# A change to a kernel

A Trainium2 kernel in raw Bass. Each change is traced through the code before it is run; then its result is given, and at the end why.

## The inputs

From the reference program:

~~~python
kernel_name = 'mk_xattn_ffn_d1_seqx_r8_8c0a59'
~~~

The reference program's inputs, by name, type and shape:

~~~text
x: float32 [32, 64, 128]
ctx_1024: float32 [32, 64, 128]
L0_xattn_Wq: float32 [128, 128]
L0_ffn_gate_W: float32 [128, 8]
L0_ffn_W1: float32 [8, 128, 256]
L0_ffn_b1: float32 [8, 256]
L0_ffn_W2: float32 [8, 256, 128]
L0_ffn_b2: float32 [8, 128]
~~~

## The kernel

This version passes the check below. Parts that the changes do not touch are left out, as marked.

~~~python
import concourse.bass as bass
from concourse import mybir
from contextlib import ExitStack
fp32 = mybir.dt.float32
fp16 = mybir.dt.float16
i32 = mybir.dt.int32
ALU = mybir.AluOpType
ACT = mybir.ActivationFunctionType
AX = mybir.AxisListType
class Chain:
    def __init__(self, engine, semaphore, base=0):
        self.engine, self.semaphore, self.base, self.count = engine, semaphore, base, 0
    def mark(self, instruction):
        instruction.then_inc(self.semaphore, 1)
        self.count += 1
    def wait(self):
        self.engine.wait_ge(self.semaphore, self.base + self.count)
    def link(self, instruction, meanwhile=None):
        self.mark(instruction)
        if meanwhile:
            meanwhile()
        self.wait()
def xattn_moe(nc, x, ctx, wq, gate_w, w1, b1, w2, b2, out):
    P = 128
    BATCH, SEQ, D = x.shape
    E, _, HID = w1.shape
    TOKENS = BATCH * SEQ
    TILES = TOKENS // P
    TG = 4
    GROUPS = TILES // TG
    GT = TG * P
    C = HID // P
    EPS = 1e-5
    SCALE = float(D) ** -0.5
    MASKED = 1e30
    SX, SW, SH = 16.0, 64.0, 16.0
# ... lines 37 to 41 left out
    PAIRS = E // 2
    NB2 = 3 * 32
    x_v = x.rearrange("b s d -> (b s) d").rearrange("(t p) d -> p t d", p=P)
    ctx_v = ctx.rearrange("b s d -> (b s) d").rearrange("(t p) d -> p t d", p=P)
# ... lines 46 to 53 left out
    with stack:
        def sb(name, shape, dt=fp32):
            return stack.enter_context(nc.sbuf_tensor(name, shape, dt))
        def bank(name):
            return stack.enter_context(nc.psum_tensor(name, [P, 512], fp32))
# ... lines 59 to 65 stand in the diff
        b2_rows = sb("b2_rows", [NB2, D])
        w1_sb = sb("w1_sb", [P, E, HID])
        w2_sb = sb("w2_sb", [P, E, C, D])
        ident = sb("ident", [P, P])
        ident16 = sb("ident16", [P, P], fp16)
        mask = sb("mask", [P, P])
# ... lines 72 to 77 stand in the diff
        w1_hi = sb("w1_hi", [P, E, HID], fp16)
        w1_lo = sb("w1_lo", [P, E, HID], fp16)
        w2_hi = sb("w2_hi", [P, E, C, D], fp16)
        w2_lo = sb("w2_lo", [P, E, C, D], fp16)
        gate_hi = sb("gate_hi", [P, E], fp16)
        gate_lo = sb("gate_lo", [P, E], fp16)
        b2_cat = sb("b2_cat", [NB2, D], fp16)
# ... lines 85 to 101 stand in the diff
        var2 = sb("var2", [P, TG])
        rstd2 = sb("rstd2", [P, TG])
        xf = sb("xf", [P, TG, D])
# ... lines 105 to 120 left out
        x_hi = sb("x_hi", [P, GROUPS, GT], fp16)
        x_lo = sb("x_lo", [P, GROUPS, GT], fp16)
        h = sb("h", [P, HB, GT])
        h_hi = sb("h_hi", [P, HB, GT], fp16)
        h_lo = sb("h_lo", [P, HB, GT], fp16)
        acc = sb("acc", [P, TILES, D])
# ... lines 127 to 157 stand in the diff
        logits_ps, below_ready, gate_exp_ready = sem("logits_ps"), sem("below_ready"), sem("gate_exp_ready")
        cat_ready, catT_ps, catT_ready, b2_ps, b2_added = (
# ... lines 160 to 178 stand in the diff
                    step()
        def over(ap, n):
            return ap.unsqueeze(2).broadcast_to([P, TG, n])
# ... lines 182 to 188 stand in the diff
                sp.dma_start(w2_sb[:, e, :, :].rearrange("p e c n -> p (e c) n"),
                             w2_v[:, 2 * p * C:(2 * p + 2) * C, :]).then_inc(w2_in[p], 16)
            weights(0)
            sp.dma_start(x_sb[:, TG:, :], x_v[:, TG:, :]).then_inc(x_in[1], 16)
            sp.dma_start(gate_sb[:, :], gate_w).then_inc(small_in, 16)
# ... lines 194 to 212 stand in the diff
                sp.dma_start(out_v[:, i:i + 2, :], acc[:, i:i + 2, :]).then_inc(out_done, 16)
            sp.wait_ge(out_done, 16 * (GROUPS - 1 + TG // 2))
        @block.tensor
        def _(pe):
            def transposes(bank, src, ts, ready, wait=lambda t: None):
# ... lines 218 to 249 stand in the diff
            def logit_product(a):
                pe.wait_ge(xlo_ready, (a + 1) * TG)
                for t in range(TG):
                    o = psC[:, t * E:(t + 1) * E]
# ... lines 254 to 256 left out
                    last = nc.tensor.matmul(o, lo, gate_hi[:, :], start=False, stop=True)
                last.then_inc(logits_ps, 1)
            cat_ps = psD[0:NB2, 0:TG * P // 2].bitcast(fp16).rearrange("p (t n) -> p t n", n=P)
            def cat_transposes(g):
                pe.wait_ge(cat_ready, g + 1)
                for t in range(TG):
                    last = nc.tensor.transpose(cat_ps[:, t, :], weight_cat[:, t, :], ident16[:, :])
                last.then_inc(catT_ps, 1)
            def b2_product(g):
                pe.wait_ge(catT_ready, g + 1)
                for t in range(TG):
                    last = nc.tensor.matmul(tiles(psD)[:, t, :], weight_catT[:, t, :], b2_cat[:, :],
                                            start=True, stop=True)
                last.then_inc(b2_ps, 1)
            def hidden_product(g, e):
# ... lines 272 to 274 left out
                pe.wait_ge(w1lo_ready, e // 2 + 1)
                for c in range(C):
# ... lines 277 to 280 left out
                    if e == 0 and c == 0:
                        pe.wait_ge(xlo_ready, (g + 1) * TG)
                    nc.tensor.matmul(psH[c][:, :], w1_hi[:, e, w], x_lo[:, g, :], start=False,
                                     stop=True).then_inc(z_ps, 1)
            def output_product(g, e):
# ... lines 286 to 288 left out
                if split:
                    pe.wait_ge(w2lo_ready, e // 2 + 1)
                else:
                    pe.wait_ge(w2_in[e // 2], 16)
                pe.wait_ge(h_ready, (n + 1) * C)
                pe.wait_ge(y_used, n + 1)
                last_expert = n_is_last(g, e)
                def add_product(t, hidden, weights, start, stop):
                    o = LAST_BANKS[t][:, 0:D] if last_expert else tiles(psY[i])[:, t, :]
                    for c in range(C):
                        last = nc.tensor.matmul(o, hidden[:, C * i + c, t * P:(t + 1) * P], weights[:, e, c, :],
                                                start=start and c == 0, stop=stop and c == C - 1)
                    if stop and (last_expert or t == TG - 1):
                        last.then_inc(y_ps, 1)
                for t in range(TG):
# ... lines 304 to 306 left out
                    else:
                        add_product(t, h, w2_sb, True, True)
                if split:
                    pe.wait_ge(hlo_ready, splits(g, e))
                    pe.wait_ge(hlo0_ready, splits(g, e))
                    for t in range(TG):
# ... lines 313 to 331 stand in the diff
                        hidden_product(g, e + 1)
                    elif attention:
                        hidden_product(g + 1, 0)
                    run(steps, 2 * e)
                    output_product(g, e)
                    run(steps, 2 * e + 1)
            pe.wait_ge(warm_zero, 1)
            for _ in range(WARM_UP):
# ... lines 340 to 374 stand in the diff
            for g in range(0, GROUPS - 1):
                group(g, True)
            group(GROUPS - 1, False)
        @block.scalar
        def _(act):
            def copy(dst, src, ready, scale=1.0):
                nc.scalar.activation(dst, src, ACT.Copy, scale=scale).then_inc(ready, 1)
            def evacuate(dst, bank, ps, ready, scale=1.0):
                def step(a, ts, banks):
                    act.wait_ge(ps, a * TG + ts[-1] + 1)
                    v = slice(ts[0], ts[-1] + 1)
# ... lines 386 to 396 stand in the diff
                    nc.scalar.activation(probs[:, t, :], neg_s[:, t, :], ACT.Exp, bias=neg_max[:, t:t + 1],
                                         scale=-1.0, accum_out=row_sum[:, t:t + 1]).then_inc(probs_ready, 1)
            def x_hi_part(a, ts, banks):
                act.wait_ge(xfT_ps, a * TG + ts[-1] + 1)
                cols = slice(ts[0] * P, (ts[-1] + 1) * P)
                nc.scalar.activation(x_hi[:, a, cols], banks["xfT"][:, cols], ACT.Copy,
                                     scale=SX).then_inc(xhi_ready, len(ts))
# ... lines 404 to 410 left out
            def hidden_relu(g, e):
                n = g * E + e
                for c in range(C):
                    act.wait_ge(z_ps, n * C + c + 1)
                    scale = SH / (SX * SW) if is_split(g, e) else 1.0
                    bias = b1T[:, int(is_split(g, e)), e * C + c:e * C + c + 1]
                    if is_split(g, e):
                        nc.scalar.activation(h_hi[:, C * (e % 2) + c, :], psH[c][:, :], ACT.Relu, bias=bias, scale=scale)
                    nc.scalar.activation(h[:, C * (e % 2) + c, :], psH[c][:, :], ACT.Relu, bias=bias,
                                         scale=scale).then_inc(h_ready, 1)
            def group(g, attention):
                a = g + 1
# ... lines 423 to 432 stand in the diff
                        hidden_relu(g, e + 1)
                    elif attention:
                        hidden_relu(g + 1, 0)
                    run(steps, 2 * e)
                    run(steps, 2 * e + 1)
            act.dma_start(wq_sb[:, :], wq).then_inc(wq_in, 16)
            def w1_hi_part(p):
                act.wait_ge(w1_in[p], 16)
                copy(w1_hi[:, 2 * p:2 * p + 2, :], w1_sb[:, 2 * p:2 * p + 2, :], w1hi_ready, scale=SW)
            def w2_hi_part(p):
# ... lines 443 to 464 stand in the diff
            hidden_relu(0, 0)
            gate_exps(0)
            w1_hi_part(3)
            w2_hi_part(3)
            for g in range(0, GROUPS - 1):
                group(g, True)
            group(GROUPS - 1, False)
        @block.gpsimd
        def _(pool):
            nc.gpsimd.memset(ident[:, :], 0.0).then_inc(const_zero, 1)
            nc.gpsimd.memset(ident16[:, :], 0.0).then_inc(const_zero, 1)
            nc.gpsimd.memset(mask[:, :], 0.0).then_inc(const_zero, 1)
# ... lines 477 to 484 left out
            nc.gpsimd.memset(mask[SEQ:P, 0:SEQ], MASKED).then_inc(const_zero, 1)
# ... lines 486 to 493 left out
            def attention_rstd(a, ts):
                v = slice(ts[0], ts[-1] + 1)
                pool.wait_ge(var2_ready, a * TG + ts[-1] + 1)
                nc.gpsimd.tensor_tensor(rstd2[:, v], var2[:, v], half[:, v], ALU.pow).then_inc(rstd2_ready, len(ts))
# ... lines 498 to 511 stand in the diff
                                        ALU.add).then_inc(base_ready, 1)
            def hidden_lo0(g, e):
                if is_split(g, e):
                    i = C * (e % 2)
# ... lines 516 to 526 stand in the diff
                    elif attention:
# ... lines 528 to 552 stand in the diff
                return nc.vector.bn_stats(stats[:, t, :], x_sb[:, t, :])
            def mean_and_var(t0, t1, chain):
                for t in range(t0, t1):
# ... lines 556 to 570 stand in the diff
                v = slice(ts[0], ts[-1] + 1)
                dve.wait_ge(probs_ready, a * TG + ts[-1] + 1)
                chain.mark(nc.vector.reciprocal(inv_sum[:, v], row_sum[:, v]))
            def residual_and_norm(a, ts, banks, chain):
                v = slice(ts[0], ts[-1] + 1)
                chain.wait()
                dve.wait_ge(attn_ps, a * TG + ts[-1] + 1)
                for t in ts:
                    last = nc.vector.scalar_tensor_tensor(
                        out=x1[:, t, :], in0=tiles(banks["attn"])[:, t, :], scalar=inv_sum[:, t:t + 1],
                        in1=x_sb[:, a * TG + t, :], op0=ALU.mult, op1=ALU.add)
                last.then_inc(x1_ready, len(ts))
                dve.wait_ge(x1_ready, a * TG + ts[-1] + 1)
                for t in ts:
                    last = nc.vector.bn_stats(stats2[:, t, :], x1[:, t, :])
                chain.link(last)
                for t in ts:
                    last = nc.vector.bn_aggr(mv2[:, t, :], stats2[:, t, :])
                chain.link(last)
                nc.vector.tensor_scalar(var2[:, v], mv2[:, v, 1], EPS, None, ALU.add).then_inc(var2_ready, len(ts))
            def second_norm(a, ts):
                for t in ts:
                    dve.wait_ge(rstd2_ready, a * TG + t + 1)
                    nc.vector.tensor_scalar(xf[:, t, :], x1[:, t, :], mv2[:, t, 0:1], rstd2[:, t:t + 1],
                                            ALU.subtract, ALU.mult).then_inc(xf_ready, 1)
            def x_lo_part(a, ts, banks):
                dve.wait_ge(xhi_ready, a * TG + ts[-1] + 1)
                cols = slice(ts[0] * P, (ts[-1] + 1) * P)
                nc.vector.scalar_tensor_tensor(out=x_lo[:, a, cols], in0=banks["xfT"][:, cols], scalar=SX,
                                               in1=x_hi[:, a, cols], op0=ALU.mult,
                                               op1=ALU.subtract).then_inc(xlo_ready, len(ts))
            first, second = top8[:, :, 0], top8[:, :, 1]
            TT = nc.vector.tensor_tensor
            def gate_top(a, chain):
# ... lines 605 to 607 left out
                for t in range(TG):
                    last = nc.vector.max(top8[:, t, :], logits[:, t, :])
                chain.link(last)
                TT(below[:, :, :], logits[:, :, :], over(first, E), ALU.subtract).then_inc(below_ready, 1)
# ... lines 612 to 624 left out
            def gate_weights(a, chain):
# ... lines 626 to 637 left out
                nc.vector.scalar_tensor_tensor(out=weight_cat[:, :, 32:32 + E], in0=weight[:, :, :], scalar=SX,
                                               in1=weight_cat[:, :, 0:E], op0=ALU.mult,
                                               op1=ALU.subtract).then_inc(cat_ready, 1)
                dve.wait_ge(cat_ready, a + 1)
            def hidden_lo(g, e):
                if is_split(g, e):
                    i = C * (e % 2) + 1
                    dve.wait_ge(h_ready, (g * E + e + 1) * C)
                    nc.vector.tensor_tensor(h_lo[:, i, :], h[:, i, :], h_hi[:, i, :],
                                            ALU.subtract).then_inc(hlo_ready, 1)
            def add_expert(g, e):
# ... lines 649 to 654 left out
                for t in range(TG):
# ... lines 656 to 660 left out
                    last = nc.vector.scalar_tensor_tensor(out=o, in0=y, scalar=weight_y[:, t, e:e + 1], in1=o,
                                                          op0=ALU.mult, op1=ALU.add)
                    if n_is_last(g, e):
                        last.then_inc(y_used, 1)
                if not n_is_last(g, e):
                    last.then_inc(y_used, 1)
            def add_b2(g):
# ... lines 668 to 670 left out
                nc.vector.scalar_tensor_tensor(out=o, in0=tiles(psD), scalar=1.0 / (SX * SW), in1=o,
                                               op0=ALU.mult, op1=ALU.add).then_inc(b2_added, 1)
                dve.wait_ge(b2_added, g + 1)
            LINKS = 2 + 14
            def group(g, attention, chain):
                a = g + 1
                steps = [(B2_ADD, lambda: add_b2(g))]
                if attention:
                    banks = LOOP_BANKS
                    steps += [(MAX, lambda: mask_and_max(a, ALL, banks)),
                              (RESIDUAL, lambda: invert_sums(a, ALL, chain)), (RESIDUAL, lambda: residual_and_norm(a, ALL, banks, chain)),
                              (NORM2, lambda: second_norm(a, ALL)), (X_LO, lambda: x_lo_part(a, ALL, banks)),
                              (GATE_TOP, lambda: gate_top(a, chain))]
                gate_choice(g, chain, [lambda: hidden_lo(g, 1), None, None, None])
                gate_weights(g, chain)
                for e in range(E):
                    if 0 < e < E - 1:
                        hidden_lo(g, e + 1)
                    elif e and attention:
                        hidden_lo(g + 1, 0)
                    run(steps, 2 * e)
                    add_expert(g, e)
                    run(steps, 2 * e + 1)
# ... lines 694 to 707 stand in the diff
                nc.vector.scalar_tensor_tensor(out=w1_lo[w], in0=w1_sb[w], scalar=SW, in1=w1_hi[w],
                                               op0=ALU.mult, op1=ALU.subtract).then_inc(w1lo_ready, 1)
            def w2_lo_part(p):
                dve.wait_ge(w2hi_ready, p + 1)
                w = (slice(None), slice(2 * p, 2 * p + 2), slice(None), slice(None))
                nc.vector.scalar_tensor_tensor(out=w2_lo[w], in0=w2_sb[w], scalar=SW, in1=w2_hi[w],
                                               op0=ALU.mult, op1=ALU.subtract).then_inc(w2lo_ready, 1)
            def small_parts():
                dve.wait_ge(small_in, 16 * 5)
                dve.wait_ge(const_ready, 4)
                nc.vector.tensor_scalar(gate_hi[:, :], gate_sb[:, :], SW, None, ALU.mult)
                rows = [slice(32 * q, 32 * q + E) for q in range(3)]
                for r in rows:
                    last = nc.vector.tensor_scalar(b2_cat[r, :], b2_rows[r, :], SW, None, ALU.mult)
                last.then_inc(small_hi, 1)
                dve.wait_ge(small_hi, 1)
                nc.vector.scalar_tensor_tensor(out=gate_lo[:, :], in0=gate_sb[:, :], scalar=SW, in1=gate_hi[:, :],
                                               op0=ALU.mult, op1=ALU.subtract)
# ... lines 726 to 754 stand in the diff
                w1_lo_part(p)
                w2_lo_part(p)
            LINKS_BEFORE = chain.count
            for g in range(0, GROUPS - 1):
                inner = Chain(dve, dve_chain, LINKS_BEFORE + g * LINKS)
                group(g, True, inner)
# ... lines 761 to 781 left out
~~~

## The check

Each version is built for the chip and then run in the instruction-level simulator with its race detector on. The run must end, and the outputs must be finite and agree with the reference within bounds. A version can fail by a data race, a semaphore race, a deadlock, NaN or inf, wrong values, a read of memory that it has not written, or a refusal by the build. The simulator fills memory that was never written with NaN and refuses most reads of bytes that still belong to an earlier tile.

## Change 1, to the kernel above

~~~diff
--- before.py
+++ after.py
@@ -59,7 +59,7 @@
         def sem(name):
             return stack.enter_context(nc.semaphore(name))
         x_sb = sb("x_sb", [P, TILES, D])
-        ctx_sb = sb("ctx_sb", [P, TG, D])
+        ctx_sb = sb("ctx_sb", [P, TILES, D])
         wq_sb = sb("wq_sb", [P, D])
         gate_sb = sb("gate_sb", [P, E])
         b1_rows = sb("b1_rows", [E * C, P])
@@ -72,6 +72,9 @@
         restart = sb("restart", [P, TG, E])
         half = sb("half", [P, TILES])
         warm = sb("warm", [P, 4 * P], fp16)
+        wq_stats = sb("wq_stats", [P, 6])
+        wq_mv = sb("wq_mv", [P, 2])
+        wq_c = sb("wq_c", [P, D])
         gram = sb("gram", [P, D])
         wqT = sb("wqT", [P, D])
         b1T = sb("b1T", [P, 2, E * C])
@@ -85,17 +88,16 @@
         stats = sb("stats", [P, TILES, 6])
         mv = sb("mv", [P, TILES, 2])
         rstd = sb("rstd", [P, TILES])
-        xn = sb("xn", [P, TG, D])
-        xnT = sb("xnT", [P, TG, P])
+        xT = sb("xT", [P, TG, P])
         ctxT = sb("ctxT", [P, TG, P])
-        gT = sb("gT", [P, TG, P])
+        keysT = sb("keysT", [P, TG, P])
+        values = sb("values", [P, TG, D])
         neg_s = sb("neg_s", [P, TG, P])
         neg_max = sb("neg_max", [P, TG])
         probs = sb("probs", [P, TG, P])
         row_sum = sb("row_sum", [P, TG])
         inv_sum = sb("inv_sum", [P, TG])
         probsT = sb("probsT", [P, TG, P])
-        uT = sb("uT", [P, TG, P])
         x1 = sb("x1", [P, TG, D])
         stats2 = sb("stats2", [P, TG, 6])
         mv2 = sb("mv2", [P, TG, 2])
@@ -127,31 +129,34 @@
         psA, psB, psC, psD = (bank(f"ps{c}") for c in "ABCD")
         psH = [bank(f"psH{i}") for i in range(2)]
         psY = [bank(f"psY{i}") for i in range(2)]
-        LOOP_BANKS = {"xnT": psA, "ctxT": psB, "gT": psC, "scores": psA, "probsT": psB, "uT": psC, "attn": psA,
+        LOOP_BANKS = {"xT": psA, "ctxT": psB, "keysT": psC, "values": psB, "scores": psA, "probsT": psB, "attn": psA,
                       "xfT": psB}
-        own = [(psH[0], psH[1]), (psC, psD), (psA, psB), (psY[0], psY[1])]
-        HEAD_BANKS = [{"xnT": i, "ctxT": j, "gT": j, "scores": i, "probsT": j, "uT": i, "attn": j, "xfT": i}
-                      for i, j in own]
+        HEAD_BANKS = [{"ctxT": p, "xT": q, "keysT": r, "values": p, "scores": q, "probsT": r, "attn": s, "xfT": s}
+                      for p, q, r, s in ((psH[0], psH[1], psC, psD), (psY[0], psY[1], psA, psB))]
         LAST_BANKS = (psY[1], psA, psB, psC)
         ALL = range(TG)
+        HALVES = list(zip((range(0, 2), range(2, 4)), HEAD_BANKS))
         def n_is_last(g, e):
             return isinstance(g, int) and g * E + e == GROUPS * E - 1
         wq_in, small_in = sem("wq_in"), sem("small_in")
-        x_in, ctx_in = [sem("x_in0"), sem("x_in_rest")], sem("ctx_in")
+        x_in, ctx_in = [sem("x_in0"), sem("x_in_rest")], [sem("ctx_in0"), sem("ctx_in_rest")]
         w1_in = [sem(f"w1_in{p}") for p in range(PAIRS)]
         w2_in = [sem(f"w2_in{p}") for p in range(PAIRS)]
         out_done = sem("out_done")
         warm_zero = sem("warm_zero")
         const_zero, const_ready = sem("const_zero"), sem("const_ready")
-        prep_ps, gram_ready, wqT_ready = sem("prep_ps"), sem("gram_ready"), sem("wqT_ready")
+        prep_ps, gram_ps, gram_ready, wqT_ready = sem("prep_ps"), sem("gram_ps"), sem("gram_ready"), sem("wqT_ready")
+        wq_c_ready, b1_ps = sem("wq_c_ready"), sem("b1_ps")
         b1_ready, small_hi, small_lo = sem("b1_ready"), sem("small_hi"), sem("small_lo")
         w1hi_ready, w1lo_ready = sem("w1hi_ready"), sem("w1lo_ready")
         w2hi_ready, w2lo_ready = sem("w2hi_ready"), sem("w2lo_ready")
-        var_ready, rstd_ready, xn_ready = sem("var_ready"), sem("rstd_ready"), sem("xn_ready")
-        xnT_ps, xnT_ready, ctxT_ps, ctxT_ready = sem("xnT_ps"), sem("xnT_ready"), sem("ctxT_ps"), sem("ctxT_ready")
-        gT_ps, gT_ready, scores_ps, neg_ready = sem("gT_ps"), sem("gT_ready"), sem("scores_ps"), sem("neg_ready")
+        var_ready, rstd_ready = sem("var_ready"), sem("rstd_ready")
+        xT_ps, xT_ready, ctxT_ps, ctxT_ready = sem("xT_ps"), sem("xT_ready"), sem("ctxT_ps"), sem("ctxT_ready")
+        keysT_ps, keysT_ready, values_ps, values_ready = (
+            sem("keysT_ps"), sem("keysT_ready"), sem("values_ps"), sem("values_ready"))
+        scores_ps, neg_ready = sem("scores_ps"), sem("neg_ready")
         probs_ready, probsT_ps, probsT_ready = sem("probs_ready"), sem("probsT_ps"), sem("probsT_ready")
-        uT_ps, uT_ready, attn_ps = sem("uT_ps"), sem("uT_ready"), sem("attn_ps")
+        attn_ps = sem("attn_ps")
         x1_ready, var2_ready, rstd2_ready = sem("x1_ready"), sem("var2_ready"), sem("rstd2_ready")
         xf_ready, xfT_ps, xhi_ready, xlo_ready = sem("xf_ready"), sem("xfT_ps"), sem("xhi_ready"), sem("xlo_ready")
         base_ready = sem("base_ready")
@@ -160,19 +165,13 @@
             sem("cat_ready"), sem("catT_ps"), sem("catT_ready"), sem("b2_ps"), sem("b2_added"))
         z_ps, h_ready, hlo0_ready, hlo_ready = sem("z_ps"), sem("h_ready"), sem("hlo0_ready"), sem("hlo_ready")
         y_ps, y_used = sem("y_ps"), sem("y_used")
-        dve_chain, centred = sem("dve_chain"), sem("centred")
+        dve_chain = sem("dve_chain")
         block = stack.enter_context(nc.Block())
         def tiles(t):
             return t[:, :].rearrange("p (t n) -> p t n", n=P)
-        XN_NEXT = 6
         CAT_T, B2_PRODUCT, B2_ADD = 3, 4, 5
-        XN_T, GRAM, SCORES, MAX, EXPS, PROBS_T, CONTEXT, VALUES = 0, 1, 2, 2, 3, 5, 6, 7
+        X_T, KEYS, VALUES, SCORES, MAX, EXPS, PROBS_T, ATTN = 0, 1, 2, 2, 2, 3, 5, 7
         RESIDUAL, NORM2, XF_T, X_LO, LOGITS, GATE_TOP = 7, 8, 11, 11, 14, 14
-        def head(stages, order=ALL):
-            for wave in range(max(stages) + TG):
-                for t in order:
-                    if wave - t in stages:
-                        stages[wave - t](t)
         def run(steps, slot):
             for at, step in steps:
                 if at == slot:
@@ -182,7 +181,7 @@
         @block.sync
         def _(sp):
             sp.dma_start(x_sb[:, 0:TG, :], x_v[:, 0:TG, :]).then_inc(x_in[0], 16)
-            sp.dma_start(ctx_sb[:, :, :], ctx_v[:, 0:TG, :]).then_inc(ctx_in, 16)
+            sp.dma_start(ctx_sb[:, 0:TG, :], ctx_v[:, 0:TG, :]).then_inc(ctx_in[0], 16)
             def weights(p):
                 e = slice(2 * p, 2 * p + 2)
                 sp.dma_start(w1_sb[:, e, :], w1_v[:, e, :]).then_inc(w1_in[p], 16)
@@ -194,19 +193,15 @@
             sp.dma_start(b1_rows[:, :], b1.rearrange("e (c p) -> (e c) p", p=P)).then_inc(small_in, 16)
             for q in range(3):
                 sp.dma_start(b2_rows[32 * q:32 * q + E, :], b2).then_inc(small_in, 16)
-            for p in range(1, PAIRS):
+            weights(1)
+            sp.dma_start(ctx_sb[:, TG:, :], ctx_v[:, TG:, :]).then_inc(ctx_in[1], 16)
+            for p in range(2, PAIRS):
                 weights(p)
-            def next_context(a):
-                sp.wait_ge(uT_ps, a * TG)
-                sp.dma_start(ctx_sb[:, :, :], ctx_v[:, bass.ts(a, TG), :]).then_inc(ctx_in, 16)
             def store(g):
                 sp.wait_ge(y_used, Y_FREE + (g + 1) * E)
                 sp.dma_start(out_v[:, bass.ts(g, TG), :], acc[:, bass.ts(g, TG), :]).then_inc(out_done, 16)
-            next_context(1)
-            for g in range(0, GROUPS - 2):
-                next_context(g + 2)
+            for g in range(0, GROUPS - 1):
                 store(g)
-            store(GROUPS - 2)
             for t in range(0, TG, 2):
                 i = (GROUPS - 1) * TG + t
                 sp.wait_ge(y_used, Y_FREE + GROUPS * E - 1 + t + 2)
@@ -218,32 +213,33 @@
                 for t in ts:
                     wait(t)
                     nc.tensor.transpose(tiles(bank)[:, t, :], src[:, t, :], ident[:, :]).then_inc(ready, 1)
-            def xn_transposes(a, ts, banks):
-                transposes(banks["xnT"], xn, ts, xnT_ps, lambda t: pe.wait_ge(xn_ready, a * TG + t + 1))
+            def x_transposes(a, ts, banks):
+                transposes(banks["xT"], x_sb[:, bass.ts(a, TG), :], ts, xT_ps)
             def ctx_transposes(a, ts, banks):
-                transposes(banks["ctxT"], ctx_sb, ts, ctxT_ps)
-            def gram_product(a, ts, banks):
-                pe.wait_ge(xnT_ready, a * TG + ts[-1] + 1)
+                transposes(banks["ctxT"], ctx_sb[:, bass.ts(a, TG), :], ts, ctxT_ps)
+            def key_product(a, ts, banks):
+                pe.wait_ge(ctxT_ready, a * TG + ts[-1] + 1)
                 cols = slice(ts[0] * P, (ts[-1] + 1) * P)
-                nc.tensor.matmul(banks["gT"][:, cols], gram[:, :], xnT[:, ts[0]:ts[-1] + 1, :], start=True,
-                                 stop=True).then_inc(gT_ps, len(ts))
+                nc.tensor.matmul(banks["keysT"][:, cols], gram[:, :], ctxT[:, ts[0]:ts[-1] + 1, :], start=True,
+                                 stop=True).then_inc(keysT_ps, len(ts))
+            def value_product(a, ts, banks):
+                pe.wait_ge(ctxT_ready, a * TG + ts[-1] + 1)
+                for t in ts:
+                    nc.tensor.matmul(tiles(banks["values"])[:, t, :], ctxT[:, t, :], wqT[:, :], start=True,
+                                     stop=True).then_inc(values_ps, 1)
             def score_product(a, ts, banks):
-                pe.wait_ge(gT_ready, a * TG + ts[-1] + 1)
-                pe.wait_ge(ctxT_ready, a * TG + ts[-1] + 1)
-                for t in ts:
-                    nc.tensor.matmul(tiles(banks["scores"])[:, t, :], gT[:, t, :], ctxT[:, t, :], start=True,
+                pe.wait_ge(keysT_ready, a * TG + ts[-1] + 1)
+                pe.wait_ge(xT_ready, a * TG + ts[-1] + 1)
+                for t in ts:
+                    nc.tensor.matmul(tiles(banks["scores"])[:, t, :], xT[:, t, :], keysT[:, t, :], start=True,
                                      stop=True).then_inc(scores_ps, 1)
             def probs_transposes(a, ts, banks):
                 transposes(banks["probsT"], probs, ts, probsT_ps, lambda t: pe.wait_ge(probs_ready, a * TG + t + 1))
-            def context_product(a, ts, banks):
+            def attention_product(a, ts, banks):
                 pe.wait_ge(probsT_ready, a * TG + ts[-1] + 1)
-                for t in ts:
-                    nc.tensor.matmul(tiles(banks["uT"])[:, t, :], ctx_sb[:, t, :], probsT[:, t, :], start=True,
-                                     stop=True).then_inc(uT_ps, 1)
-            def value_product(a, ts, banks):
-                pe.wait_ge(uT_ready, a * TG + ts[-1] + 1)
-                for t in ts:
-                    nc.tensor.matmul(tiles(banks["attn"])[:, t, :], uT[:, t, :], wqT[:, :], start=True,
+                pe.wait_ge(values_ready, a * TG + ts[-1] + 1)
+                for t in ts:
+                    nc.tensor.matmul(tiles(banks["attn"])[:, t, :], probsT[:, t, :], values[:, t, :], start=True,
                                      stop=True).then_inc(attn_ps, 1)
             def xf_transposes(a, ts, banks):
                 transposes(banks["xfT"], xf, ts, xfT_ps, lambda t: pe.wait_ge(xf_ready, a * TG + t + 1))
@@ -313,19 +309,18 @@
                         add_product(t, h_lo, w2_hi, False, last_expert or t == TG - 1)
             def group(g, attention):
                 a, banks = g + 1, LOOP_BANKS
-                def ctx_step():
-                    pe.wait_ge(ctx_in, 16 * (a + 1))
-                    ctx_transposes(a, ALL, banks)
-                def gram_step():
+                def key_step():
                     pe.wait_ge(below_ready, a)
-                    gram_product(a, ALL, banks)
+                    key_product(a, ALL, banks)
+                def probs_step():
+                    pe.wait_ge(values_ready, (a + 1) * TG)
+                    probs_transposes(a, ALL, banks)
                 steps = [(CAT_T, lambda: cat_transposes(g)), (B2_PRODUCT, lambda: b2_product(g))]
                 if attention:
-                    steps += [(XN_T, lambda: xn_transposes(a, ALL, banks)), (XN_T, ctx_step),
-                              (GRAM, gram_step),
+                    steps += [(X_T, lambda: ctx_transposes(a, ALL, banks)), (X_T, lambda: x_transposes(a, ALL, banks)),
+                              (KEYS, key_step), (VALUES, lambda: value_product(a, ALL, banks)),
                               (SCORES, lambda: score_product(a, ALL, banks)),
-                              (PROBS_T, lambda: probs_transposes(a, ALL, banks)),
-                              (CONTEXT, lambda: context_product(a, ALL, banks)), (VALUES, lambda: value_product(a, ALL, banks)),
+                              (PROBS_T, probs_step), (ATTN, lambda: attention_product(a, ALL, banks)),
                               (XF_T, lambda: xf_transposes(a, ALL, banks)), (LOGITS, lambda: logit_product(a))]
                 for e in range(E):
                     if e < E - 1:
@@ -340,35 +335,42 @@
                 nc.tensor.matmul(psA[:, :], warm[:, 0:P], warm[:, :], start=True, stop=True)
             pe.wait_ge(const_ready, 1)
             pe.wait_ge(wq_in, 16)
-            nc.tensor.matmul(psY[1][:, 0:D], wq_sb[:, :], wq_sb[:, :], start=True, stop=True)
-            nc.tensor.transpose(psY[1][:, D:2 * D], wq_sb[:, :], ident[:, :]).then_inc(prep_ps, 1)
-            def both_transposes(t):
-                banks = HEAD_BANKS[t]
-                if t == 0:
-                    pe.wait_ge(ctx_in, 16)
-                ctx_transposes(0, [t], banks)
-                xn_transposes(0, [t], banks)
-            def first_gram(t):
-                if t == 0:
-                    pe.wait_ge(wqT_ready, 1)
-                gram_product(0, [t], HEAD_BANKS[t])
-            def stage(product):
-                return lambda t: product(0, [t], HEAD_BANKS[t])
-            head({0: both_transposes, 1: first_gram, 2: stage(score_product), 3: stage(probs_transposes),
-                  4: stage(context_product), 5: stage(value_product), 9: stage(xf_transposes)})
-            pe.wait_ge(x1_ready, 2)
+            nc.tensor.transpose(psB[:, 0:P], wq_sb[:, :], ident[:, :]).then_inc(prep_ps, 1)
+            pe.wait_ge(wq_c_ready, 1)
+            nc.tensor.matmul(psD[:, 0:D], wq_sb[:, :], wq_c[:, :], start=True, stop=True).then_inc(gram_ps, 1)
+            pe.wait_ge(ctx_in[0], 16)
+            for ts, banks in HALVES:
+                ctx_transposes(0, ts, banks)
+            pe.wait_ge(x_in[0], 16)
+            for ts, banks in HALVES:
+                x_transposes(0, ts, banks)
+            pe.wait_ge(gram_ready, 1)
+            pe.wait_ge(wqT_ready, 1)
+            for ts, banks in HALVES:
+                key_product(0, ts, banks)
+                value_product(0, ts, banks)
+            for ts, banks in HALVES:
+                score_product(0, ts, banks)
+            for ts, banks in HALVES:
+                probs_transposes(0, ts, banks)
+            for ts, banks in HALVES:
+                attention_product(0, ts, banks)
             pe.wait_ge(small_in, 16 * 5)
-            nc.tensor.transpose(psD[:, 0:E * C], b1_rows[:, :], ident[0:E * C, 0:E * C]).then_inc(prep_ps, 1)
+            nc.tensor.transpose(psY[0][:, 0:E * C], b1_rows[:, :], ident[0:E * C, 0:E * C]).then_inc(b1_ps, 1)
+            pe.wait_ge(ctx_in[1], 16)
+            pe.wait_ge(x_in[1], 16)
+            for ts, banks in HALVES:
+                xf_transposes(0, ts, banks)
             pe.wait_ge(w1lo_ready, 1)
-            for t in range(TG):
-                pe.wait_ge(xlo_ready, t + 1)
-                tok = slice(t * P, (t + 1) * P)
+            for ts, banks in HALVES:
+                pe.wait_ge(xlo_ready, ts[-1] + 1)
+                tok = slice(ts[0] * P, (ts[-1] + 1) * P)
                 for c in range(C):
                     w = slice(c * P, (c + 1) * P)
                     nc.tensor.matmul(psH[c][:, tok], w1_hi[:, 0, w], x_hi[:, 0, tok], start=True, stop=False)
                     nc.tensor.matmul(psH[c][:, tok], w1_hi[:, 0, w], x_lo[:, 0, tok], start=False, stop=False)
                     last = nc.tensor.matmul(psH[c][:, tok], w1_lo[:, 0, w], x_hi[:, 0, tok], start=False, stop=True)
-                    if t == TG - 1:
+                    if ts[-1] == TG - 1:
                         last.then_inc(z_ps, 1)
             pe.wait_ge(small_lo, 1)
             logit_product(0)
@@ -386,11 +388,11 @@
                     nc.scalar.activation(dst[:, v, :], tiles(banks[bank])[:, v, :], ACT.Copy,
                                          scale=scale).then_inc(ready, len(ts))
                 return step
-            xn_out = evacuate(xnT, "xnT", xnT_ps, xnT_ready)
+            x_out = evacuate(xT, "xT", xT_ps, xT_ready)
             ctx_out = evacuate(ctxT, "ctxT", ctxT_ps, ctxT_ready)
-            gram_out = evacuate(gT, "gT", gT_ps, gT_ready)
+            keys_out = evacuate(keysT, "keysT", keysT_ps, keysT_ready)
+            values_out = evacuate(values, "values", values_ps, values_ready)
             probs_out = evacuate(probsT, "probsT", probsT_ps, probsT_ready)
-            context_out = evacuate(uT, "uT", uT_ps, uT_ready)
             def softmax(a, ts, banks):
                 for t in ts:
                     act.wait_ge(neg_ready, a * TG + t + 1)
@@ -423,10 +425,9 @@
                 steps = [(CAT_T, lambda: cat_out(g))]
                 banks = LOOP_BANKS
                 if attention:
-                    steps += [(XN_T, lambda: xn_out(a, ALL, banks)), (XN_T, lambda: ctx_out(a, ALL, banks)),
-                              (GRAM, lambda: gram_out(a, ALL, banks)), (EXPS, lambda: softmax(a, ALL, banks)),
-                              (PROBS_T, lambda: probs_out(a, ALL, banks)),
-                              (CONTEXT, lambda: context_out(a, ALL, banks)),
+                    steps += [(X_T, lambda: ctx_out(a, ALL, banks)), (X_T, lambda: x_out(a, ALL, banks)),
+                              (KEYS, lambda: keys_out(a, ALL, banks)), (VALUES, lambda: values_out(a, ALL, banks)),
+                              (EXPS, lambda: softmax(a, ALL, banks)), (PROBS_T, lambda: probs_out(a, ALL, banks)),
                               (XF_T, lambda: x_hi_part(a, ALL, banks)), (GATE_TOP, lambda: gate_exps(a))]
                 for e in range(E):
                     if e < E - 1:
@@ -443,22 +444,24 @@
                 act.wait_ge(w2_in[p], 16)
                 copy(w2_hi[:, 2 * p:2 * p + 2, :, :], w2_sb[:, 2 * p:2 * p + 2, :, :], w2hi_ready, scale=SW)
             act.wait_ge(prep_ps, 1)
-            copy(gram[:, :], psY[1][:, 0:D], gram_ready, scale=-SCALE)
-            copy(wqT[:, :], psY[1][:, D:2 * D], wqT_ready)
-            def both_out(t):
-                ctx_out(0, [t], HEAD_BANKS[t])
-                xn_out(0, [t], HEAD_BANKS[t])
-            def stage(step):
-                return lambda t: step(0, [t], HEAD_BANKS[t])
-            def second_weights(t):
-                if t == 0:
-                    w1_hi_part(1)
-                    w2_hi_part(1)
-            head({0: both_out, 1: stage(gram_out), 2: stage(softmax), 3: stage(probs_out),
-                  4: stage(context_out), 8: second_weights, 9: stage(x_hi_part)})
-            act.wait_ge(prep_ps, 2)
-            nc.scalar.activation(b1T[:, 0, :], psD[:, 0:E * C], ACT.Copy, scale=SX * SW)
-            copy(b1T[:, 1, :], psD[:, 0:E * C], b1_ready, scale=SH)
+            copy(wqT[:, :], psB[:, 0:P], wqT_ready)
+            act.wait_ge(gram_ps, 1)
+            copy(gram[:, :], psD[:, 0:D], gram_ready, scale=-SCALE)
+            for ts, banks in HALVES:
+                ctx_out(0, ts, banks)
+            for ts, banks in HALVES:
+                keys_out(0, ts, banks)
+            for ts, banks in HALVES:
+                softmax(0, ts, banks)
+            for ts, banks in HALVES:
+                probs_out(0, ts, banks)
+            act.wait_ge(b1_ps, 1)
+            nc.scalar.activation(b1T[:, 0, :], psY[0][:, 0:E * C], ACT.Copy, scale=SX * SW)
+            copy(b1T[:, 1, :], psY[0][:, 0:E * C], b1_ready, scale=SH)
+            w1_hi_part(1)
+            w2_hi_part(1)
+            for ts, banks in HALVES:
+                x_hi_part(0, ts, banks)
             act.wait_ge(b1_ready, 1)
             w1_hi_part(2)
             w2_hi_part(2)
@@ -498,14 +501,6 @@
             def first_rstd(t, n):
                 nc.gpsimd.tensor_tensor(rstd[:, bass.ds(t, n)], mv[:, bass.ds(t, n), 1], half[:, 0:n],
                                         ALU.pow).then_inc(rstd_ready, n)
-            def first_norm(a):
-                pool.wait_ge(xnT_ps, a * TG)
-                mean, inv = (over(v, D) for v in (mv[:, bass.ts(a, TG), 0], rstd[:, bass.ts(a, TG)]))
-                first_rstd(a * TG, TG)
-                nc.gpsimd.tensor_tensor(xn[:, :, :], x_sb[:, bass.ts(a, TG), :], mean, ALU.subtract).then_inc(centred, 1)
-                pool.wait_ge(centred, a)
-                pool.wait_ge(rstd_ready, (a + 1) * TG)
-                nc.gpsimd.tensor_tensor(xn[:, :, :], xn[:, :, :], inv, ALU.mult).then_inc(xn_ready, TG)
             def base_sum(a):
                 pool.wait_ge(xf_ready, (a + 1) * TG)
                 nc.gpsimd.tensor_tensor(acc[:, bass.ts(a, TG), :], x1[:, :, :], xf[:, :, :],
@@ -516,11 +511,9 @@
                     pool.wait_ge(h_ready, (g * E + e) * C + 1)
                     nc.gpsimd.tensor_tensor(h_lo[:, i, :], h[:, i, :], h_hi[:, i, :],
                                             ALU.subtract).then_inc(hlo0_ready, 1)
-            def group(g, attention, norm):
+            def group(g, attention):
                 a = g + 1
                 steps = [(NORM2, lambda: attention_rstd(a, ALL)), (XF_T, lambda: base_sum(a))] if attention else []
-                if norm:
-                    steps += [(XN_NEXT, lambda: first_norm(a + 1))]
                 for e in range(E):
                     if e < E - 1:
                         hidden_lo0(g, e + 1)
@@ -528,25 +521,22 @@
                         hidden_lo0(g + 1, 0)
                     run(steps, 2 * e)
                     run(steps, 2 * e + 1)
-            for t in range(TG):
-                pool.wait_ge(var_ready, t + 1)
-                first_rstd(t, 1)
+            pool.wait_ge(var_ready, TG)
+            first_rstd(0, TG)
             pool.wait_ge(w1_in[0], 16)
             nc.gpsimd.tensor_scalar(w1_hi[:, 0:2, :], w1_sb[:, 0:2, :], SW, None, ALU.mult).then_inc(w1hi_ready, 1)
             pool.wait_ge(w2_in[0], 16)
             nc.gpsimd.tensor_scalar(w2_hi[:, 0:2, :, :], w2_sb[:, 0:2, :, :], SW, None,
                                     ALU.mult).then_inc(w2hi_ready, 1)
-            pool.wait_ge(var_ready, 2 * TG)
-            first_norm(1)
-            for t in range(TG):
-                attention_rstd(0, [t])
+            for ts, banks in HALVES:
+                attention_rstd(0, ts)
             base_sum(0)
+            pool.wait_ge(var_ready, TILES)
+            first_rstd(TG, TILES - TG)
             hidden_lo0(0, 0)
-            pool.wait_ge(var_ready, TILES)
-            for g in range(0, GROUPS - 2):
-                group(g, True, True)
-            group(GROUPS - 2, True, False)
-            group(GROUPS - 1, False, False)
+            for g in range(0, GROUPS - 1):
+                group(g, True)
+            group(GROUPS - 1, False)
         @block.vector
         def _(dve):
             def row_stats(t):
@@ -556,15 +546,13 @@
                     last = nc.vector.bn_aggr(mv[:, t, :], stats[:, t, :])
                 chain.link(last)
                 nc.vector.tensor_scalar(mv[:, t0:t1, 1], mv[:, t0:t1, 1], EPS, None, ALU.add).then_inc(var_ready, t1 - t0)
-            def first_norm(t):
-                dve.wait_ge(rstd_ready, t + 1)
-                nc.vector.tensor_scalar(xn[:, t, :], x_sb[:, t, :], mv[:, t, 0:1], rstd[:, t:t + 1],
-                                        ALU.subtract, ALU.mult).then_inc(xn_ready, 1)
             def mask_and_max(a, ts, banks):
                 dve.wait_ge(scores_ps, a * TG + ts[-1] + 1)
+                dve.wait_ge(rstd_ready, TG if a == 0 else TILES)
                 for t in ts:
                     nc.vector.tensor_tensor_reduce(
-                        out=neg_s[:, t, :], in0=tiles(banks["scores"])[:, t, :], in1=mask[:, :], scale=1.0,
+                        out=neg_s[:, t, :], in0=tiles(banks["scores"])[:, t, :], in1=mask[:, :],
+                        scale=rstd[:, a * TG + t:a * TG + t + 1],
                         scalar=3e38, op0=ALU.add, op1=ALU.min,
                         accum_out=neg_max[:, t:t + 1]).then_inc(neg_ready, 1)
             def invert_sums(a, ts, chain):
@@ -694,14 +682,23 @@
             nc.vector.memset(warm[:, :], 0.0).then_inc(warm_zero, 1)
             dve.sem_inc(y_used, Y_FREE)
             chain = Chain(dve, dve_chain)
+            dve.wait_ge(wq_in, 16)
+            chain.link(nc.vector.bn_stats(wq_stats[:, :], wq_sb[:, :]))
+            chain.link(nc.vector.bn_aggr(wq_mv[:, :], wq_stats[:, :]))
+            nc.vector.tensor_scalar(wq_c[:, :], wq_sb[:, :], wq_mv[:, 0:1], None, ALU.subtract).then_inc(wq_c_ready, 1)
             dve.wait_ge(x_in[0], 16)
             for t in range(TG):
-                chain.link(row_stats(t))
-                mean_and_var(t, t + 1, chain)
-            for t in range(TG):
-                first_norm(t)
-            def first_residual(t):
-                residual_and_norm(0, [t], HEAD_BANKS[t], chain)
+                last = row_stats(t)
+            chain.link(last)
+            mean_and_var(0, TG, chain)
+            for ts, banks in HALVES:
+                v = slice(ts[0], ts[-1] + 1)
+                dve.wait_ge(xT_ps, ts[-1] + 1)
+                nc.vector.tensor_copy(xT[:, v, :], tiles(banks["xT"])[:, v, :]).then_inc(xT_ready, 2)
+            def first_values(ts, banks):
+                v = slice(ts[0], ts[-1] + 1)
+                dve.wait_ge(values_ps, ts[-1] + 1)
+                nc.vector.tensor_copy(values[:, v, :], tiles(banks["values"])[:, v, :]).then_inc(values_ready, 2)
             def w1_lo_part(p):
                 dve.wait_ge(w1hi_ready, p + 1)
                 w = (slice(None), slice(2 * p, 2 * p + 2), slice(None))
@@ -726,29 +723,31 @@
                 nc.vector.scalar_tensor_tensor(out=b2_cat[rows[2], :], in0=b2_rows[rows[2], :], scalar=SW,
                                                in1=b2_cat[rows[2], :], op0=ALU.mult,
                                                op1=ALU.subtract).then_inc(small_lo, 1)
-            def second_group_stats():
+            def more_stats(t0, t1):
                 dve.wait_ge(x_in[1], 16)
-                for t in range(TG, 2 * TG):
-                    last = row_stats(t)
-                chain.link(last)
-                mean_and_var(TG, 2 * TG, chain)
-            def more_stats(n):
-                for t in range((n + 1) * TG, (n + 2) * TG):
+                for t in range(t0, t1):
                     last = row_stats(t)
                 return last
-            def first_max(t):
-                mask_and_max(0, [t], HEAD_BANKS[t])
-                for part in ([small_parts], [second_group_stats],
-                             [lambda: more_stats(1), lambda: w1_lo_part(0)], [])[t]:
-                    part()
-            head({2: first_max, 4: lambda t: invert_sums(0, [t], chain), 5: first_residual,
-                  7: lambda t: second_norm(0, [t]), 10: lambda t: x_lo_part(0, [t], HEAD_BANKS[t])}, order=ALL[::-1])
-            chain.mark(more_stats(2))
+            small_parts()
+            for ts, banks in HALVES:
+                first_values(ts, banks)
+            for ts, banks in HALVES:
+                mask_and_max(0, ts, banks)
+            w1_lo_part(0)
+            for ts, banks in HALVES:
+                invert_sums(0, ts, chain)
+                residual_and_norm(0, ts, banks, chain)
+            more_stats(TG, 2 * TG)
+            for ts, banks in HALVES:
+                second_norm(0, ts)
             w2_lo_part(0)
+            for ts, banks in HALVES:
+                x_lo_part(0, ts, banks)
+            chain.mark(more_stats(2 * TG, TILES))
             w1_lo_part(1)
             w2_lo_part(1)
             chain.wait()
-            mean_and_var(2 * TG, TILES, chain)
+            mean_and_var(TG, TILES, chain)
             hidden_lo(0, 0)
             gate_top(0, chain)
             for p in range(2, PAIRS):
~~~

### Trace

1. Inventory of the diff, in order.
- Hunk 1: `ctx_sb` becomes `[P, TILES, D]`.
- Hunk 2: adds `wq_stats`, `wq_mv`, `wq_c`.
- Hunk 3: `xn`, `xnT`, `gT`, `uT` give way to `xT`, `keysT`, `values`.
- Hunk 4: new `LOOP_BANKS`, two-entry `HEAD_BANKS`, `HALVES`; `ctx_in` is a pair; adds `gram_ps`, `wq_c_ready`, `b1_ps` and the keys/values semaphores.
- Hunk 5: slots renumbered; `head` and `centred` removed.
- Hunks 6-7 (sync): ctx loaded in two DMAs, `next_context` removed.
- Hunks 8-10 (PE): new products, `key_step`, `probs_step`, head by halves.
- Hunks 11-13 (ACT): evacuations renamed, head by halves, `w1_hi_part(1)` and `w2_hi_part(1)` after the b1 copies.
- Hunks 14-16 (Pool): both `first_norm` calls removed, `first_rstd(0, TG)` and `first_rstd(TG, TILES - TG)`.
- Hunks 17-19 (DVE): `scale=rstd[...]`, centred `wq_c`, xT and values copies, new head order.

2. Is the algebra kept? The old `gram` is wqᵀwq. The new one is wqᵀ·wq_c, and `wq_c` subtracts each row's mean, so it equals G·C with C the centring matrix. `keysT` = (GC)ᵀctxᵀ = C·G·ctxᵀ, and x·C is x minus its mean. The product with lhsT `xT` has queries on partitions, so a per-partition `rstd` is the right factor. The mask 1e30 stays huge whether `rstd` multiplies it or not. probs·(ctx·wqT) equals the old (probs·ctx)·wqT. Values agree.

3. Is `scale=` as a `[P,1]` operand legal? The Trainium skill's page on VectorE says that a scalar operand can be an immediate or a `[P, 1]` operand. It does not say whether this builder call takes one in `scale`. This is a residual risk. The bytes themselves are written: `dve.wait_ge(rstd_ready, TG if a == 0 else TILES)`, with Pool adding 4 and then 12, total 16.

4. Sizes. The old code calls `more_stats(1)`, `more_stats(2)`, then `mean_and_var(2 * TG, TILES)`, so stats reach tile 16: TILES = 16, GROUPS = 4. `ctx_sb` grows by 12*128*4 = 6 KiB, and the three new wq tensors add about 0.5 KiB. `half[:, 0:12]` lies inside `[P, TILES]`. Growth is small.

5. Head banks, half 0: ctxT psH0, xT psH1, keysT psC, values psH0, scores psH1, probsT psC, attn/xfT psD. Half 1: psY0, psY1, psA, psY0, psY1, psA, psB.
- values over ctxT: `value_product` waits `ctxT_ready` 2 or 4, closed.
- scores over xT: `pe.wait_ge(xT_ready, ...)` covers the DVE copy.
- probsT over keysT: `score_product` waited `keysT_ready`.
- attn on psD and psB: PE waited `gram_ready` and `wqT_ready`.
- b1 on psY0: `attention_product` waited `values_ready` 4, so the DVE copy is done.
- First hidden product on psH0/psH1: values read is behind `values_ready`; scores read is behind `neg_ready`, then ACT, then `probs_ready`. No collision.

6. Loop banks, a = 1. Slot 0 puts ctxT on psB and xT on psA; earlier readers are behind `xlo_ready` 4 and `xf_ready`. keysT on psC waits `below_ready` 1. values on psB is after `ctxT_ready` 8; probsT on psB is behind `pe.wait_ge(values_ready, (a + 1) * TG)` = 8. attn on psA follows `probs_ready`, which follows the DVE scores read. xfT on psB follows `probsT_ready`. a = 2 and a = 3 repeat this with 12 and 16.

7. Removed waits. `next_context` guarded reuse of `ctx_sb`; each tile now has its own bytes. PE waits `ctx_in[1]` and `x_in[1]` before the loop. The SBUF `xT` and `values` pass from DVE writes to ACT writes; ACT waits `xT_ps` or `values_ps` 8, which PE issues after waiting for 4, so increments of those semaphores are ordered.

8. Cycles? DVE `small_parts` waits for DMAs and constants only. DVE reaches the xT copies after stats; PE issues x transposes after `wq_c_ready`, which DVE gave earlier. Pool gives rstd after `var_ready` 4. ACT softmax needs `neg_ready`; `b1_ps` comes after attention. No cycle is found. The loop chain still has one mark and two links in the printed attention part, as before, so `LINKS` holds.

9. `more_stats(TG, 2 * TG)` drops its return value. The later `chain.mark(more_stats(2 * TG, TILES))` and `chain.wait()` cover it, because the DVE queue is strict FIFO and the mark is on a later bn_stats.

10. The moved weight parts: who increments `w1hi_ready`? Pool for part 0: `nc.gpsimd.tensor_scalar(w1_hi[:, 0:2, :], ...).then_inc(w1hi_ready, 1)`. ACT for parts 1 to 3, through `copy(..., w1hi_ready, ...)`. DVE `w1_lo_part(0)` waits `w1hi_ready >= 1`. Can ACT's part 1 supply that 1?

11. Before the change: `w1_lo_part(0)` ran in `first_max(2)`, wave 4, and max of tile 3 ran in wave 5. ACT's `softmax` of tile 3 waited for `neg_ready` 4, and `second_weights` ran in wave 8. So ACT's increment was strictly after the DVE wait.

12. After: DVE runs `mask_and_max` for both halves, giving `neg_ready` 4, and only then `w1_lo_part(0)`. ACT needs `neg_ready` 4, `probsT_ps` 4, `b1_ps` 1 and `w1_in[1]` before `w1_hi_part(1)`. `b1_ps` needs `attention_product`, hence `values_ready` 4, which DVE gave before the max. None of these needs a DVE instruction after the max.

13. Does Pool order it? Pool's only contribution on this path is `rstd_ready` 4, from `first_rstd(0, TG)`, issued before `pool.wait_ge(w1_in[0], 16)` and the w1_hi write. Two DMAs give no order either: `w1_in[1]` says nothing of Pool's completion. So the 0→1 step of `w1hi_ready` may come from Pool or from ACT, and the DVE wait for 1 can be met by either. If ACT's comes first, `w1_lo` reads `w1_hi[:, 0:2, :]` unwritten or half written.

14. `w2hi_ready` has the same shape. DVE has waited `rstd2_ready`, which Pool gives after its w2_hi write, so the data of part 0 is safe. Yet `w2_lo_part(0)` now stands before `x_lo_part`, whose `xhi_ready` wait formerly put ACT's part 1 increment before this wait. It is now concurrent with it. This is weaker than step 13.

15. Weighing. Banks, values and liveness close. The fault is the lost order between Pool's and ACT's increments of `w1hi_ready` around DVE's wait for 1. In ordinary timing Pool is likely first, so values would come out right, but a race detector should report a wait that different increments can meet. Less likely are a refusal of the pointer `scale`, or a detector that accepts the observed order. The forecast is a semaphore race.

Verdict before the run: it fails with a semaphore race (chance of passing: 35 in 100).

### Result

The version failed with a semaphore race.

~~~text
SemaphoreRace: Activation (I-1498) increments semaphore 127:w1hi_ready from 1 to 2 and is not ordered after DVE (I-1913)'s wait for it >= 1, which can be met by Pool (I-1794) (incremented it to 1) and also by this update: on hardware the wait may pass after either.
~~~

## Trying a fix

Step 13 found it: Pool (I-1794) supplies the 1 for `w1_lo_part(0)`'s wait (DVE I-1913), and Activation's I-1498 in `w1_hi_part(1)` is unordered with both. The repair orders it after Pool's increment; step 14's `w2hi_ready` slip needs the same.

~~~diff
--- before.py
+++ after.py
@@ -459,5 +459,7 @@
             nc.scalar.activation(b1T[:, 0, :], psY[0][:, 0:E * C], ACT.Copy, scale=SX * SW)
             copy(b1T[:, 1, :], psY[0][:, 0:E * C], b1_ready, scale=SH)
+            act.wait_ge(w1hi_ready, 1)
             w1_hi_part(1)
+            act.wait_ge(w2hi_ready, 1)
             w2_hi_part(1)
             for ts, banks in HALVES:
~~~

Each Activation increment of the two semaphores now follows Pool's increment, the one that DVE's wait for 1 counts, so the first 1 can only mean part 0. No new cycle: before those increments Pool waits only for `var_ready` 4 and the weight DMAs, none of which needs Activation's later work. No space or count changes. The remaining risk is a second fault, in a left-out wait or in the reordered head, that this race hid. Chance of passing: 85 in 100.

The patched version passed the check.

The pass shows both counters clean in the simulator; the patched version was not run on a chip. The wait on `w1hi_ready` cures the fault. It gives up overlap: `w1_hi_part(1)` cannot start before Pool's part 0 is done. Calling `w1_lo_part(0)` before the second `mask_and_max` is another place (not run). "needs the same" is unproven for `w2hi_ready`. In "waits only for `var_ready` 4", the "only" guesses at Pool's left-out lines.

## Why change 1 failed

The tries' cause stands. The rule: unless increments that the waiting engine already knows of meet the wait, an increment that could meet it in place of one that it counted must be ordered after that wait, or after the increments that it counted. Before the change the first held, through the max of the last tile; the patch supplies the second. By the code a chip could be harmed: if ACT's increment came first, `w1_lo` would be computed from unfinished `w1_hi` (not run).

The trace in hindsight. Steps 10 to 13 decided it, and step 13 names the engines, the semaphore and the 0→1 ambiguity that the message reports.

Step 8 miscounts: "one mark and two links in the printed attention part". The printed attention steps hold one mark and three links: `invert_sums` marks, `residual_and_norm` links twice, and `gate_top` links once more. Its claim that `LINKS` holds also rests on left-out gate lines, though the change edits none of them. Its "DMAs and constants only" leaves out the wait in `small_parts` for `small_hi`, which DVE raises itself just before, so no cycle follows. Step 13's "only contribution" leaves out Pool's constants, such as the memsets of `mask`; they also stand before the `w1_hi` write, so the conclusion holds.

Step 14's "same shape" holds for the order of ACT's increment alone: it is ordered after neither the wait nor Pool's increment. The wait differs: `second_norm` waits for `rstd2_ready`, which Pool raises after its part 0 increment, so that increment already meets the wait in `w2_lo_part(0)`, and a chip would read finished data, as the step says. The message names only `w1hi_ready`, which does not show whether the check would also report `w2hi_ready`. No run tested the patch without its second wait, so the need for it is not shown.

The patched version keeps `scale=rstd[...]` and the bank plan, which settles step 3's doubt for the build and steps 5 to 8 for the simulator only.

To carry over. When a change moves a wait or an increment on a counter that more than one engine or DMA raises, check, unless increments that the waiting engine already knows of meet the wait, that every increment able to meet a low wait is the intended one, or is ordered after that wait or after the increments that it counts.
